# A change to a kernel

A Trainium2 kernel in Tile for eight cores. Each change is traced through the code before it is run; then its result is given, and at the end why.

## The inputs

From the reference program:

~~~python
kernel_name = 'mk_xattn_ffn_d2_seqx_r8_e258b0'
~~~

The reference program's inputs, by name, type and shape, before any split over the cores:

~~~text
x: bfloat16 [4, 256, 256]
ctx_1024: bfloat16 [4, 256, 128]
fside_BxS2xS2_0: bfloat16 [4, 256, 256]
L0_xattn_Wq: bfloat16 [128, 128]
L0_xattn_bq: bfloat16 [128]
L0_xattn_Wk: bfloat16 [128, 128]
L0_xattn_bk: bfloat16 [128]
L0_ffn_w_fc: bfloat16 [1024, 256]
L0_ffn_w_proj: bfloat16 [256, 1024]
L1_ffn_Wq: bfloat16 [256, 512]
L1_ffn_keys: bfloat16 [4, 128, 2, 64]
L1_ffn_e_down: bfloat16 [2048, 256]
L1_ffn_e_up: bfloat16 [2048, 256]
~~~

## The kernel

This version passes the check below.

~~~python
import numpy as np
import concourse.bass as bass
from concourse import mybir
F32 = mybir.dt.float32
BF = mybir.dt.bfloat16
F16 = mybir.dt.float16
I8 = mybir.dt.int8
U16 = mybir.dt.uint16
A = mybir.AluOpType
ACT = mybir.ActivationFunctionType
X = mybir.AxisListType.X
CORES = ("core_a", "core_b", "hbm")
BATCH = ("core_a", "core_b")
LN_EPS = 1e-5
EPS = 1e-6
R127 = float(np.float32(1.0 / 127.0))
def input_shard_spec():
    return {
        "x": (BATCH, "hbm", None),
        "ctx_1024": (BATCH, None, None),
        "fside_BxS2xS2_0": (BATCH, None, None),
        "L0_ffn_w_fc": (CORES, None),
        "L0_ffn_w_proj": (None, CORES),
    }
def fl(ap):
    return ap.rearrange("p a b -> p (a b)")
def kernel(tc, ins, outs):
    nc = tc.nc
    with nc.allow_low_precision(reason="16-bit operands, fp32 accumulation"), tc.tile_pool(
        name="sb", bufs=1
    ) as sb, tc.tile_pool(name="ps", bufs=1, space=bass.MemoryType.PSUM) as ps, tc.manual_schedule():
        body(tc, nc, ins, outs, sb, ps)
def body(tc, nc, ins, outs, sb, ps):
    V, S, P, T = nc.vector, nc.scalar, nc.gpsimd, nc.tensor
    def st(shape, dt, name):
        return sb.tile(shape, dt, name=name)
    cnt = [0]
    def pt(shape, dt=F32):
        cnt[0] += 1
        return ps.tile(shape, dt, name=f"p{cnt[0]}", tag="g", bufs=7)
    SH = np.linspace(0.4, 1.0, 16).astype(np.float32)
    cf = np.zeros((128, 176), np.float32)
    cf[:, 0:128] = np.eye(128)
    cf[:, 128:144] = SH * np.float32(0.5)
    cf[:, 144:160] = np.float32(1.0) / SH
    cf[:, 160:162] = -0.5
    cf[:, 162:164] = 0.5
    cf[:, 164:166] = -0.5
    for g in range(4):
        cf[32 * g:32 * g + 32, 168 + g] = 1.0
    cf[0:64, 172] = 1.0
    cf[64:128, 173] = 1.0
    ch = np.zeros((128, 256), np.float16)
    ch[:, 0:128] = np.eye(128)
    ch[:, 128 + 127] = 1.0
    ci = np.broadcast_to(np.repeat(np.arange(128), 8).astype(np.float16), (1, 1024))
    wns = [st([128, 2, 128], BF, f"wn{j}") for j in range(2)]
    nc.sync.dma_start(out=fl(wns[0][:]), in_=ins["L0_ffn_w_fc"][:, :])
    nc.scalar.dma_start(out=wns[1][:], in_=ins["L0_ffn_w_proj"][:, :].rearrange("(t p) h -> p t h", p=128))
    cF = st([128, 176], F32, "cF")
    nc.sync.dma_start(out=cF[:], in_=nc.inline_tensor(cf, name="cf")[:, :])
    x0 = st([128, 256], BF, "x0")
    nc.scalar.dma_start(out=x0[:], in_=ins["x"][0, :, :])
    wqk = st([128, 2, 128], BF, "wqk")
    nc.scalar.dma_start(out=wqk[:, 0, :], in_=ins["L0_xattn_Wq"][:, :])
    ctxn = st([128, 2, 128], BF, "ctxn")
    nc.sync.dma_start(out=ctxn[:], in_=ins["ctx_1024"][0, :, :].rearrange("(t p) c -> p t c", p=128))
    nc.scalar.dma_start(out=wqk[:, 1, :], in_=ins["L0_xattn_Wk"][:, :])
    bq = st([128, 1], BF, "bq")
    nc.sync.dma_start(out=bq[:], in_=ins["L0_xattn_bq"][:].unsqueeze(1))
    cH = st([128, 256], F16, "cH")
    nc.sync.dma_start(out=cH[:], in_=nc.inline_tensor(ch, name="ch")[:, :])
    fsn = st([128, 2, 256], BF, "fsn")
    nc.sync.dma_start(out=fsn[:], in_=ins["fside_BxS2xS2_0"][0, :, :].rearrange("(t p) c -> p t c", p=128))
    wqpT = st([128, 4, 256], BF, "wqpT")
    nc.sync.dma_start_transpose(out=wqpT[:], in_=ins["L1_ffn_Wq"][:, :])
    keyT = st([128, 1, 512], BF, "keyT")
    nc.sync.dma_start_transpose(
        out=keyT[:], in_=ins["L1_ffn_keys"][:, :, :, :].rearrange("h k s c -> (h k) (s c)")
    )
    fsT = st([128, 2, 256], BF, "fsT")
    nc.sync.dma_start_transpose(out=fsT[:], in_=ins["fside_BxS2xS2_0"][0, :, :])
    edT = st([128, 2, 2048], BF, "edT")
    nc.sync.dma_start_transpose(out=edT[:], in_=ins["L1_ffn_e_down"][:, :])
    eup = st([128, 16, 256], BF, "eup")
    nc.sync.dma_start(out=eup[:], in_=ins["L1_ffn_e_up"][:, :].rearrange("(i p) d -> p i d", p=128))
    iot = st([128, 128, 8], F16, "iot")
    nc.sync.dma_start(out=fl(iot[:]), in_=nc.inline_tensor(np.ascontiguousarray(ci), name="ci")[:, :].to_broadcast([128, 1024]))
    idf = cF[:, 0:128]
    half = cF[:, 128:144]
    invs = cF[:, 144:160]
    idh = cH[:, 0:128]
    e127 = cH[:, 128:256]
    pidv = nc.vector.partition_id()
    lo = nc.vector.snap((pidv // 2) * 2)
    def ln_stats(xin, nm, between=None):
        s6 = st([128, 6], F32, nm + "s6")
        V.bn_stats(out=s6[:], in_=xin)
        if between:
            between()
        mv = st([128, 2], F32, nm + "mv")
        V.bn_aggr(out=mv[:], in_=s6[:])
        rs = st([128, 1], F32, nm + "rs")
        ve = st([128, 1], F32, nm + "ve")
        V.tensor_scalar(out=ve[:], in0=mv[:, 1:2], scalar1=LN_EPS, scalar2=None, op0=A.add)
        P.tensor_tensor(out=rs[:], in0=ve[:], in1=cF[:, 160:161], op=A.pow)
        return mv, rs
    def ln_apply(xin, mv, rs, nm, dt):
        xn = st([128, 256], dt, nm + "xn")
        V.tensor_scalar(out=xn[:], in0=xin, scalar1=mv[:, 0:1], scalar2=rs[:], op0=A.subtract, op1=A.mult)
        return xn
    def tposeh(src, n):
        p = pt([128, n, 128], F16)
        for k in range(n):
            T.transpose(p[:, k, :], src[:, k * 128:(k + 1) * 128], idh)
        return p
    def bcast(dst, col):
        T.transpose(dst, col.to_broadcast([128, 128]), idf)
    wvs = [w[:].rearrange("p a (b e) -> p (a b) e", e=64) for w in wns]
    amax = st([128, 8], F32, "amax")
    for j in range(2):
        V.tensor_reduce(out=amax[:, 4 * j:4 * j + 4], in_=wvs[j], axis=X, op=A.max, apply_absolute_value=True)
    base = st([128, 8], F32, "base")
    V.tensor_scalar(out=base[:], in0=amax[:], scalar1=1e-8, scalar2=float(np.float32(1.0 / 15.0)),
                    op0=A.max, op1=A.mult)
    invb = st([128, 8], F32, "invb")
    V.reciprocal(invb[:], base[:])
    wf = st([128, 8, 64], F32, "wf")
    u = st([128, 512], F32, "u")
    wf2 = fl(wf[:])
    idb = st([128, 128], BF, "idb")
    for j in range(2):
        r = slice(4 * j, 4 * j + 4)
        V.tensor_tensor(out=wf[:, r], in0=wvs[j], in1=invb[:, r].unsqueeze(2).to_broadcast([128, 4, 64]), op=A.mult)
        pu = pt([128, 256])
        for k in range(2):
            T.transpose(pu[:, k * 128:(k + 1) * 128], wf2[:, (2 * j + k) * 128:(2 * j + k + 1) * 128], idf)
        S.activation(u[:, 256 * j:256 * j + 256], pu[:], ACT.Abs)
    V.tensor_copy(idb[:], idf)
    sel = st([128, 2], F16, "sel")
    V.tensor_copy(sel[:], cF[:, 172:174])
    mv0 = ln_stats(x0[:], "l0")
    xn0 = ln_apply(x0[:], *mv0, "l0", F16)
    err = ps.tile([128, 4, 2, 16], F32, name="err", tag="err", bufs=1)
    Q = {}
    def s0():
        Q["pa"] = pa = pt([128, 512])
        T.matmul(pa[:, 0:128], lhsT=wqk[:, 0, :], rhs=wqk[:, 1, :], start=True, stop=True)
        T.matmul(pa[:, 128:129], lhsT=wqk[:, 1, :], rhs=bq[:], start=True, stop=True)
        Q["pc"] = pc = pt([128, 256], BF)
        for k in range(2):
            T.transpose(pc[:, k * 128:(k + 1) * 128], ctxn[:, k, :], idb[:])
    def s1():
        pa = Q["pa"]
        Q["ctxT"] = ctxT = st([128, 256], BF, "ctxT")
        V.tensor_copy(ctxT[:], Q["pc"][:])
        Q["ahl"] = ahl = st([128, 2, 128], BF, "ahl")
        S.copy(ahl[:, 0, :], pa[:, 0:128])
        Q["beta"] = beta = st([128, 1], F32, "beta")
        V.tensor_copy(beta[:], pa[:, 128:129])
    def s2():
        V.tensor_tensor(out=Q["ahl"][:, 1, :], in0=Q["pa"][:, 0:128], in1=Q["ahl"][:, 0, :], op=A.subtract)
    def s3():
        Q["pp"] = pp = pt([128, 256])
        for k in range(2):
            T.matmul(pp[:], lhsT=Q["ahl"][:, k, :], rhs=Q["ctxT"][:], start=(k == 0), stop=(k == 1))
    def s4():
        Q["phl"] = phl = st([128, 2, 256], BF, "phl")
        S.activation(phl[:, 0, :], Q["pp"][:], ACT.Identity, bias=Q["beta"][:])
    def s5():
        V.scalar_tensor_tensor(out=Q["phl"][:, 1, :], in0=Q["pp"][:], scalar=Q["beta"][:], in1=Q["phl"][:, 0, :],
                               op0=A.add, op1=A.subtract)
    def s6():
        Q["pe"] = pe = [pt([128, 256]) for _ in range(2)]
        for mt in range(2):
            for k in range(2):
                T.matmul(pe[mt][:], lhsT=Q["phl"][:, k, mt * 128:(mt + 1) * 128], rhs=Q["ctxT"][:],
                         start=(k == 0), stop=(k == 1))
    nmax = st([128, 2], F32, "nmax")
    ex = st([128, 2, 256], F32, "ex")
    Q["ex"] = ex
    Q["sm"] = sm = st([128, 2], F32, "sm")
    def s7(mt):
        V.tensor_reduce(out=nmax[:, mt:mt + 1], in_=Q["pe"][mt][:], axis=X, op=A.max, negate=True)
        if mt == 0:
            Q["px0"] = tposeh(xn0, 2)
    def s8(mt):
        S.activation(ex[:, mt, :], Q["pe"][mt][:], ACT.Exp, bias=nmax[:, mt:mt + 1], accum_out=sm[:, mt:mt + 1])
    def s10():
        Q["att"] = att = st([128, 2, 256], F16, "att")
        for mt in range(2):
            S.activation(att[:, mt, :], Q["ex"][:, mt, :], ACT.Copy, scale=rsm[:, mt:mt + 1])
    def s11():
        Q["pat"] = pat = pt([128, 2, 256], F16)
        for nt in range(2):
            for mt in range(2):
                T.transpose(pat[:, nt, mt * 128:(mt + 1) * 128], Q["att"][:, mt, nt * 128:(nt + 1) * 128], idh)
    def s12():
        Q["attT"] = attT = st([128, 2, 256], F16, "attT")
        S.copy(fl(attT[:]), fl(Q["pat"][:]))
    def s13():
        Q["px"] = px = pt([128, 256])
        for nt in range(2):
            T.matmul(px[:], lhsT=Q["xn0T"][:, nt, :], rhs=Q["attT"][:, nt, :], start=(nt == 0), stop=(nt == 1))
    def s14():
        Q["x1"] = x1 = st([128, 256], F32, "x1")
        V.tensor_tensor(out=x1[:], in0=Q["px"][:], in1=x0[:], op=A.add)
    scr = [pt([128, 512])]
    wrm = fsn
    def warm(n, cols=512):
        for _ in range(n):
            T.matmul(scr[0][:, 0:cols], lhsT=idb[:], rhs=fl(wrm[:])[:, 0:cols], start=True, stop=True)
    early = {2: s1, 6: s4}
    late = {3: s2, 4: s3, 8: s5, 9: s6}
    s0()
    QB = 5
    for k in range(16):
        y = sb.tile([128, 512], F32, name="qy", tag="qy", bufs=QB)
        P.tensor_scalar(out=y[:], in0=u[:], scalar1=float(np.float32(1.0) / SH[k]), scalar2=192.5,
                        op0=A.mult, op1=A.add)
        hi = y[:].bitcast(BF).rearrange("p (n two) -> p n two", two=2)[:, :, 1]
        t = sb.tile([128, 512], F32, name="qt", tag="qt", bufs=QB)
        V.scalar_tensor_tensor(out=t[:], in0=hi, scalar=207.0, in1=y[:], op0=A.min, op1=A.subtract)
        if k in early:
            early[k]()
        e2 = sb.tile([128, 512], F16, name="qe", tag="qe", bufs=QB)
        if k == 11:
            Q["psq"] = (t, e2)
        else:
            S.activation(e2[:], t[:], ACT.Square, bias=half[:, k:k + 1], scale=float(SH[k]))
        if k in late:
            late[k]()
        if k == 11:
            continue
        for c in range(4):
            T.matmul(err[:, c, :, k], lhsT=e2[:, c * 128:(c + 1) * 128], rhs=sel[:], start=True, stop=True)
        if k >= 1:
            warm(5, 128)
    for mt in range(2):
        s7(mt)
        s8(mt)
    Q["xn0T"] = xn0T = st([128, 2, 128], F16, "xn0T")
    rsm = st([128, 2], F32, "rsm")
    V.reciprocal(rsm[:, 0:1], sm[:, 0:1])
    V.tensor_copy(fl(xn0T[:]), fl(Q["px0"][:]))
    V.reciprocal(rsm[:, 1:2], sm[:, 1:2])
    s10()
    t, e2 = Q["psq"]
    e1 = st([128, 512], F32, "e1")
    P.tensor_scalar(out=e1[:], in0=t[:], scalar1=float(SH[11]), scalar2=float(SH[11] * np.float32(0.5)),
                    op0=A.mult, op1=A.add)
    P.tensor_tensor(out=e2[:], in0=e1[:], in1=e1[:], op=A.mult)
    for c in range(4):
        T.matmul(err[:, c, :, 11], lhsT=e2[:, c * 128:(c + 1) * 128], rhs=sel[:], start=True, stop=True)
    everyA = st([128, 8, 256], F16, "everyA")
    everyB = st([128, 8, 256], F16, "everyB")
    axall = st([128, 8, 2], F32, "axall")
    aaall = st([128, 8, 1], F32, "aaall")
    oall = st([128, 8, 256], BF, "oall")
    with tc.collective(replica_groups=[list(range(8))],
                       shared_outs=[everyA[:], everyB[:], axall[:], aaall[:], oall[:]], sems=5) as cc:
        msk = st([128, 8, 16], F32, "msk")
        zi = st([128, 8, 64], I8, "zi")
        z = st([128, 8, 64], F32, "z")
        wdq = st([128, 4, 128], F16, "wdq")
        emin, ib, sc = [st([128, 8], F32, n) for n in ("emin", "ib", "sc")]
        ev = err[:].rearrange("p c h s -> p (c h) s")
        halves = (slice(0, 4), slice(4, 8))
        for r in halves:
            V.tensor_reduce(out=emin[:, r], in_=ev[:, r], axis=X, op=A.min)
        for r in halves:
            V.tensor_tensor(out=msk[:, r], in0=ev[:, r], in1=emin[:, r].unsqueeze(2).to_broadcast([128, 4, 16]),
                            op=A.is_le)
        warm(4, 128)
        for r in halves:
            V.tensor_tensor(out=msk[:, r], in0=msk[:, r], in1=invs.unsqueeze(1).to_broadcast([128, 4, 16]), op=A.mult)
        s11()
        s12()
        warm(7, 128)
        for r in halves:
            V.tensor_reduce(out=ib[:, r], in_=msk[:, r], axis=X, op=A.max)
        ws = [st([128, 256], F16, n) for n in ("wsA", "wsB")]
        def zz(r):
            V.tensor_tensor(out=z[:, r], in0=wf[:, r], in1=ib[:, r].unsqueeze(2).to_broadcast([128, 4, 64]), op=A.mult)
        def zq(r):
            V.tensor_scalar(out=zi[:, r], in0=z[:, r], scalar1=15.0, scalar2=-15.0, op0=A.min, op1=A.max)
        def zd(j):
            r = halves[j]
            V.tensor_tensor(out=fl(wdq[:, 2 * j:2 * j + 2]).rearrange("p (b e) -> p b e", e=64), in0=zi[:, r],
                            in1=sc[:, r].unsqueeze(2).to_broadcast([128, 4, 64]), op=A.mult)
            pw = pt([128, 2, 128], F16)
            for k in range(2):
                T.transpose(pw[:, k, :], wdq[:, 2 * j + k, :], idh)
            S.copy(ws[j][:], fl(pw[:]))
        zz(halves[0])
        V.reciprocal(sc[:], ib[:])
        zq(halves[0])
        V.tensor_tensor(out=sc[:], in0=sc[:], in1=base[:], op=A.mult)
        s13()
        zd(0)
        warm(6, 128)
        zz(halves[1])
        s14()
        cc.remote_dma_broadcast_einops(everyA[:], ws[0][:], remote_sem=cc.sems[0], repeat="R p f -> S p R f")
        x1 = Q["x1"]
        zq(halves[1])
        mv1 = ln_stats(x1[:], "l1", lambda: zd(1))
        warm(6, 128)
        S.preload_act_table(ACT.Silu)
        cc.remote_dma_broadcast_einops(everyB[:], ws[1][:], remote_sem=cc.sems[4], repeat="R p f -> S p R f")
        scr[0] = ps.tile([128, 512], F32, name="scr", tag="err", bufs=1)
        km = st([128, 2, 2, 512], F16, "km")
        def keyproj(dt, s):
            pk = pt([128, 512])
            for h in range(4):
                T.matmul(pk[:, h * 128:(h + 1) * 128],
                         lhsT=wqpT[s * 64:(s + 1) * 64, h, dt * 128:(dt + 1) * 128],
                         rhs=keyT[s * 64:(s + 1) * 64, 0, h * 128:(h + 1) * 128], start=True, stop=True)
            return pk
        pks = [keyproj(dt, 0) for dt in range(2)]
        raw = st([128, 3], F32, "raw")
        xn1 = ln_apply(x1[:], *mv1, "l1", F16)
        px1 = tposeh(xn1, 2)
        warm(6, 128)
        xn1T = st([128, 2, 128], F16, "xn1T")
        V.tensor_copy(fl(xn1T[:]), fl(px1[:]))
        V.tensor_reduce(out=raw[:, 2:3], in_=Q["ctxT"][:], axis=X, op=A.max, apply_absolute_value=True)
        V.tensor_reduce(out=raw[:, 0:2], in_=fsT[:], axis=X, op=A.max, apply_absolute_value=True)
        V.tensor_scalar(out=raw[:], in0=raw[:], scalar1=EPS, scalar2=None, op0=A.max)
        V.reciprocal(raw[:], raw[:])
        cc.wait_inc(cc.sems[0], 16, acquire=[everyA[:]])
        h2 = st([128, 8, 128], F16, "h2")
        phs = []
        for g in range(4):
            ph = pt([128, 2, 128])
            for j in range(2):
                for dt in range(2):
                    T.matmul(ph[:, j, :], lhsT=everyA[:, g * 2 + j, dt * 128:(dt + 1) * 128],
                             rhs=xn1T[:, dt, :], start=(dt == 0), stop=(dt == 1))
            hr = st([128, 2, 128], F32, f"hr{g}")
            S.activation(hr[:], ph[:], ACT.Relu)
            if g == 1:
                P.tensor_tensor(out=h2[:, g * 2:g * 2 + 2, :], in0=hr[:], in1=hr[:], op=A.mult)
            else:
                V.scalar_tensor_tensor(out=h2[:, g * 2:g * 2 + 2, :], in0=ph[:], scalar=0.0, in1=hr[:],
                                       op0=A.max, op1=A.mult)
        cc.wait_inc(cc.sems[4], 16, acquire=[everyB[:]])
        py = pt([128, 256])
        jo = (0, 1, 4, 5, 2, 3, 6, 7)
        for j in jo:
            T.matmul(py[:], lhsT=h2[:, j, :], rhs=everyB[:, j, :], start=(j == jo[0]), stop=(j == jo[-1]))
        for dt in range(2):
            S.copy(km[:, dt, 0, :], pks[dt][:])
        fsa = st([128, 2, 256], BF, "fsa")
        S.activation(fsa[:], fsn[:], ACT.Abs)
        cta = st([128, 2, 128], BF, "cta")
        S.activation(cta[:], ctxn[:], ACT.Abs)
        for dt in range(2):
            pk = keyproj(dt, 1)
            S.copy(km[:, dt, 1, :], pk[:])
        warm(3)
        x2 = st([128, 256], F32, "x2")
        V.tensor_tensor(out=x2[:], in0=py[:], in1=x1[:], op=A.add)
        mv2 = ln_stats(x2[:], "l2")
        xn2 = ln_apply(x2[:], *mv2, "l2", F32)
        pxT = pt([128, 2, 128])
        for k in range(2):
            T.transpose(pxT[:, k, :], xn2[:, k * 128:(k + 1) * 128], idf)
        warm(6)
        axs = st([128, 2], F32, "axs")
        V.tensor_reduce(out=axs[:], in_=pxT[:], axis=X, op=A.max, apply_absolute_value=True)
        cc.remote_dma_broadcast_einops(axall[:], axs[:], remote_sem=cc.sems[1], repeat="R p f -> S p R f")
        xa = st([128, 256], F32, "xa")
        S.activation(xa[:], xn2[:], ACT.Abs)
        xT = st([128, 2, 128], F32, "xT")
        S.copy(fl(xT[:]), fl(pxT[:]))
        cc.wait_inc(cc.sems[1], 16, acquire=[axall[:]])
        def smooth(allr, rawc, n, nm):
            a0 = fl(allr[:, bass.ds(lo, 1), :])
            a1 = fl(allr[:, bass.ds(lo + 1, 1), :])
            ax = st([128, n], F32, nm + "ax")
            V.scalar_tensor_tensor(out=ax[:], in0=a0, scalar=EPS, in1=a1, op0=A.max, op1=A.max)
            rt = st([128, n], F32, nm + "rt")
            for k in range(n):
                V.tensor_scalar(out=rt[:, k:k + 1], in0=ax[:, k:k + 1], scalar1=raw[:, rawc + k:rawc + k + 1],
                                scalar2=EPS * EPS, op0=A.mult, op1=A.max)
            s2 = st([128, n], F32, nm + "s2")
            P.tensor_tensor(out=s2[:], in0=rt[:], in1=cF[:, 162:162 + n], op=A.pow)
            si = st([128, n], F32, nm + "si")
            V.reciprocal(si[:], s2[:])
            Ri, Rs = pt([128, n, 128]), pt([128, n, 128])
            for k in range(n):
                bcast(Rs[:, k, :], s2[:, k:k + 1])
            for k in range(n):
                bcast(Ri[:, k, :], si[:, k:k + 1])
            return s2, si, fl(Ri[:]), fl(Rs[:])
        def rowmax(am, i, src, R, n, nm):
            jk = st([128, n], F32, f"{nm}jk{i}")
            V.tensor_tensor_reduce(out=jk[:], in0=src, in1=R, scale=1.0, scalar=0.0, op0=A.mult, op1=A.max,
                                   accum_out=am[:, i:i + 1])
        def scale_of(am2, am, sl):
            V.tensor_scalar(out=am2[:, sl], in0=am[:, sl], scalar1=EPS, scalar2=R127, op0=A.max, op1=A.mult)
        s2a, sia, R1i, R1s = smooth(axall, 0, 2, "r1")
        warm(3)
        am, am2, inv1 = [st([128, 3], F32, n) for n in ("q1am", "q1am2", "q1inv")]
        xi = st([128, 2, 128], I8, "xi")
        wi = st([128, 2, 256], I8, "wi")
        xqT = st([128, 2, 128], BF, "xqT")
        wqT = st([128, 2, 256], BF, "wqT")
        R3 = st([128, 128], F32, "R3")
        Bx, Bxs, Bw = pt([128, 128]), pt([128, 128]), pt([128, 2, 128])
        def xstt(dt):
            V.scalar_tensor_tensor(out=xi[:, dt, :], in0=xT[:, dt, :], scalar=sia[:, dt:dt + 1], in1=Bx[:],
                                   op0=A.mult, op1=A.mult)
        rowmax(am, 1, fsa[:, 0, :], R1s, 256, "q1")
        rowmax(am, 2, fsa[:, 1, :], R1s, 256, "q1")
        scale_of(am2, am, slice(1, 3))
        rowmax(am, 0, xa[:], R1i, 256, "q1")
        V.reciprocal(inv1[:, 1:3], am2[:, 1:3])
        for i in range(2):
            bcast(Bw[:, i, :], inv1[:, 1 + i:2 + i])
        scale_of(am2, am, slice(0, 1))
        def wstt(dt):
            V.scalar_tensor_tensor(out=wi[:, dt, :], in0=fsT[:, dt, :], scalar=s2a[:, dt:dt + 1], in1=fl(Bw[:]),
                                   op0=A.mult, op1=A.mult)
            S.copy(wqT[:, dt, :], wi[:, dt, :])
        wstt(0)
        V.reciprocal(inv1[:, 0:1], am2[:, 0:1])
        bcast(Bx[:], inv1[:, 0:1])
        bcast(Bxs[:], am2[:, 0:1])
        warm(2)
        wstt(1)
        xstt(0)
        xstt(1)
        S.copy(R3[:], Bxs[:])
        S.copy(fl(xqT[:]), fl(xi[:]))
        pg, pu2 = pt([128, 128]), pt([128, 128])
        for dt in range(2):
            for w, p in ((0, pg), (1, pu2)):
                T.matmul(p[:], lhsT=wqT[:, dt, w * 128:(w + 1) * 128], rhs=xqT[:, dt, :],
                         start=(dt == 0), stop=(dt == 1))
            if dt == 0:
                warm(1, 128)
        warm(2)
        gs = st([128, 128], F32, "gs")
        V.scalar_tensor_tensor(out=gs[:], in0=pg[:], scalar=am2[:, 1:2], in1=R3[:], op0=A.mult, op1=A.mult)
        sg = st([128, 128], F32, "sg")
        S.activation(sg[:], gs[:], ACT.Silu)
        us = st([128, 128], F32, "us")
        V.scalar_tensor_tensor(out=us[:], in0=pu2[:], scalar=am2[:, 2:3], in1=R3[:], op0=A.mult, op1=A.mult)
        aT = st([128, 128], F32, "aT")
        V.tensor_tensor(out=aT[:], in0=us[:], in1=sg[:], op=A.mult)
        aas = st([128, 1], F32, "aas")
        V.tensor_reduce(out=aas[:], in_=aT[:], axis=X, op=A.max, apply_absolute_value=True)
        cc.remote_dma_broadcast_einops(aaall[:], aas[:], remote_sem=cc.sems[2], repeat="R p f -> S p R f")
        pa2 = pt([128, 128])
        T.transpose(pa2[:], aT[:], idf)
        warm(4)
        aa = st([128, 128], F32, "aa")
        S.activation(aa[:], pa2[:], ACT.Abs)
        cc.wait_inc(cc.sems[2], 16, acquire=[aaall[:]])
        s2b, sib, R2i, R2s = smooth(aaall, 2, 1, "r2")
        warm(3)
        bm, bm2, inv2 = [st([128, 3], F32, n) for n in ("q2am", "q2am2", "q2inv")]
        ai = st([128, 128], I8, "ai")
        ci8 = st([128, 256], I8, "ci8")
        aqT = st([128, 128], BF, "aqT")
        cqT = st([128, 256], BF, "cqT")
        W3 = st([128, 256], F32, "W3")
        Ba, Bc, Bcs = pt([128, 128]), pt([128, 2, 128]), pt([128, 2, 128])
        rowmax(bm, 1, cta[:, 0, :], R2s, 128, "q2")
        rowmax(bm, 2, cta[:, 1, :], R2s, 128, "q2")
        scale_of(bm2, bm, slice(1, 3))
        rowmax(bm, 0, aa[:], R2i, 128, "q2")
        V.reciprocal(inv2[:, 1:3], bm2[:, 1:3])
        for i in range(2):
            bcast(Bc[:, i, :], inv2[:, 1 + i:2 + i])
        scale_of(bm2, bm, slice(0, 1))
        V.scalar_tensor_tensor(out=ci8[:], in0=Q["ctxT"][:], scalar=s2b[:], in1=fl(Bc[:]), op0=A.mult, op1=A.mult)
        S.copy(cqT[:], ci8[:])
        V.reciprocal(inv2[:, 0:1], bm2[:, 0:1])
        bcast(Ba[:], inv2[:, 0:1])
        for i in range(2):
            bcast(Bcs[:, i, :], bm2[:, 1 + i:2 + i])
        V.scalar_tensor_tensor(out=ai[:], in0=aT[:], scalar=sib[:], in1=Ba[:], op0=A.mult, op1=A.mult)
        S.copy(aqT[:], ai[:])
        S.copy(W3[:], fl(Bcs[:]))
        warm(2)
        pd = pt([128, 256])
        T.matmul(pd[:], lhsT=aqT[:], rhs=cqT[:], start=True, stop=True)
        warm(6)
        x3 = st([128, 256], F32, "x3")
        V.scalar_tensor_tensor(out=x3[:], in0=pd[:], scalar=bm2[:, 0:1], in1=W3[:], op0=A.mult, op1=A.mult)
        V.tensor_tensor(out=x3[:], in0=x3[:], in1=x2[:], op=A.add)
        vbd = [st([128, 16, 4, 16], F16, f"vbd{i}") for i in range(2)]
        for v in vbd:
            P.memset(v[:], 0.0)
        mv3 = ln_stats(x3[:], "l3")
        xn3 = ln_apply(x3[:], *mv3, "l3", F16)
        px3 = tposeh(xn3, 2)
        xn3T = st([128, 2, 128], F16, "xn3T")
        V.tensor_copy(fl(xn3T[:]), fl(px3[:]))
        psim = [pt([128, 512]) for _ in range(2)]
        for s in (1, 0):
            for dt in range(2):
                T.matmul(psim[s][:], lhsT=xn3T[:, dt, :], rhs=km[:, dt, s, :], start=(dt == 0), stop=(dt == 1))
        s1c = st([128, 4, 16], F32, "s1c")
        S.copy(s1c[:], psim[0][:].rearrange("p (h k) -> p h k", h=4)[:, :, 0:16])
        sil = st([128, 16, 128], F16, "sil")
        for g in range(4):
            phd = pt([128, 4, 128])
            for j in range(4):
                for dt in range(2):
                    i1 = g * 4 + j
                    T.matmul(phd[:, j, :], lhsT=edT[:, dt, i1 * 128:(i1 + 1) * 128], rhs=xn3T[:, dt, :],
                             start=(dt == 0), stop=(dt == 1))
            S.activation(sil[:, g * 4:(g + 1) * 4, :], phd[:], ACT.Silu)
        warm(9)
        t2 = st([128, 4, 8], F32, "t2")
        t1 = st([128, 4, 8], F32, "t1")
        i2 = st([128, 4, 8], U16, "i2")
        for h in range(4):
            V.max(out=t2[:, h, :], in_=psim[1][:, h * 128:(h + 1) * 128])
        for h in range(4):
            V.max_index(out=i2[:, h, :], in_max=t2[:, h, :], in_values=psim[1][:, h * 128:(h + 1) * 128])
        for h in range(4):
            V.max(out=t1[:, h, :], in_=psim[0][:, h * 128:(h + 1) * 128])
        al = st([128, 4, 8, 8], F32, "al")
        V.tensor_tensor(out=al[:], in0=t1[:].unsqueeze(3).to_broadcast([128, 4, 8, 8]),
                        in1=t2[:].unsqueeze(2).to_broadcast([128, 4, 8, 8]), op=A.add)
        i2T = st([128, 32], U16, "i2T")
        V.transpose(out=i2T[:], in_=fl(i2[:]))
        vs = st([128, 16, 4, 8], F32, "vs")
        P.tensor_tensor(
            out=vs[:], in0=s1c[:].rearrange("p h k -> p k h").unsqueeze(3).to_broadcast([128, 16, 4, 8]),
            in1=t2[:].unsqueeze(1).to_broadcast([128, 16, 4, 8]), op=A.add)
        top = st([128, 4, 8], F32, "top")
        for h in range(4):
            V.max(out=top[:, h, :], in_=al[:, h].rearrange("p a b -> p (a b)"))
        thr = st([128, 4], F32, "thr")
        V.tensor_scalar(out=thr[:], in0=top[:, :, 7], scalar1=0.0, scalar2=None, op0=A.max)
        vv = st([128, 16, 4, 8], F16, "vv")
        sums = st([128, 5], F32, "sums")
        rl = st([128, 32], F32, "rl")
        V.tensor_scalar(out=rl[:], in0=fl(top[:]), scalar1=0.0, scalar2=0.0, op0=A.max, op1=A.add,
                        accum_out=sums[:, 4:5])
        for h in range(4):
            V.scalar_tensor_tensor(out=vv[:, :, h, :], in0=vs[:, :, h, :], scalar=thr[:, h:h + 1],
                                   in1=vs[:, :, h, :], op0=A.is_ge, op1=A.mult, accum_out=sums[:, h:h + 1])
        for _ in range(8):
            T.matmul(scr[0][:], lhsT=idh, rhs=vv[:].rearrange("p a b c -> p (a b c)"), start=True, stop=True)
        nex = st([128, 2], F32, "nex")
        V.tensor_reduce(out=nex[:, 0:1], in_=sums[:, 0:4], axis=X, op=A.add, negate=True)
        vT = st([128, 32, 16], F16, "vT")
        V.transpose(out=vT[:].rearrange("p t i -> p i t"), in_=vv[:].rearrange("p a b c -> p a (b c)"))
        V.tensor_tensor(out=nex[:, 1:2], in0=sums[:, 4:5], in1=nex[:, 0:1], op=A.add)
        for i in range(2):
            for g, eng in ((0, V), (1, S), (2, S), (3, V)):
                r = slice(32 * g, 32 * g + 32)
                (eng.copy if eng is S else eng.tensor_copy)(vbd[i][r, :, g, :], vT[r, 16 * i:16 * i + 16, :])
        dg = st([128, 128], F16, "dg")
        S.activation(dg[:], idh, ACT.Copy, scale=nex[:, 1:2])
        ohs = []
        for q in range(4):
            oh = st([128, 128, 8], F16, f"oh{q}")
            ohs.append(oh)
            V.tensor_tensor(out=oh[:], in0=iot[:], in1=i2T[:, 8 * q:8 * q + 8].unsqueeze(1).to_broadcast([128, 128, 8]),
                            op=A.is_equal)
        G = st([128, 16, 128], F16, "G")
        Gv = G[:].rearrange("p i (g t) -> p g i t", g=4)
        Sv = sil[:].rearrange("p i (g t) -> p g i t", g=4)
        Dv = dg[:].rearrange("p (g t) -> p g t", g=4)
        for q in range(4):
            qs = slice(q * 8, (q + 1) * 8)
            pW = pt([128, 4, 16, 8])
            pWf = pW[:].rearrange("p g i t -> p (g i) t")
            for j in range(8):
                tl = q * 8 + j
                T.matmul(pWf[:, :, j], lhsT=ohs[q][:, :, j], rhs=fl(vbd[tl // 16][:, tl % 16]),
                         start=(j == 0), stop=False, skip_group_check=True)
            T.matmul(pW[:, :, 15], lhsT=e127, rhs=Dv[:, :, qs], start=False, stop=True, skip_group_check=True)
            wc = st([128, 4, 16, 8], F16, f"wc{q}")
            S.copy(wc[:], pW[:])
            warm(1 if q < 3 else 4, 256)
            V.tensor_tensor(out=Gv[:, :, :, qs], in0=wc[:], in1=Sv[:, :, :, qs], op=A.mult)
        po = pt([128, 256])
        for i1 in range(16):
            T.matmul(po[:], lhsT=G[:, i1, :], rhs=eup[:, i1, :], start=(i1 == 0), stop=(i1 == 15))
        ob = st([128, 256], BF, "ob")
        V.tensor_tensor(out=ob[:], in0=po[:], in1=x3[:], op=A.add)
        cc.remote_dma_broadcast_einops(oall[:], ob[:], remote_sem=cc.sems[3], repeat="R p f -> S p R f")
        cc.wait_inc(cc.sems[3], 16, acquire=[oall[:]])
    nc.sync.dma_start(out=outs[0][:, :, :].rearrange("b (h p) d -> p (b h) d", p=128), in_=oall[:])
~~~

## The check

Each version is built for the chip and then run in the instruction-level simulator with its race detector on. The run must end, and the outputs must be finite and agree with the reference within bounds. A version can fail by a data race, a semaphore race, a deadlock, NaN or inf, wrong values, a read of memory that it has not written, or a refusal by the build. The simulator fills memory that was never written with NaN and refuses most reads of bytes that still belong to an earlier tile. Tile gives a tile its slot at its first write; tiles of one tag take their slots in the order in which the code first writes them, while other ready work may be reordered; a deadlock over slots is found when the kernel is built. The race detector takes semaphore waits and drains, with what follows from them, as order. Queue order serves between TensorE's matmuls and transposes, except in the row-tile case below; on another engine it does not order a compute instruction's write after an earlier compute instruction's read, whatever the distance. It also counts as data races, when nothing orders them, two engines on one PSUM bank and 32-partition quadrant, reads included; two matmuls from different row tiles of one tiling mode into one bank and quadrant; and two Pool instructions in which different Q7 cores both read or both write the same 16 partitions, the cores being counted from each operand's start partition. A wait on an engine's compute instruction covers its earlier compute instructions. Most reads of SBUF or PSUM bytes last written under another tensor's name are refused, padding included.

## Change 1, to the kernel above

~~~diff
--- before.py
+++ after.py
@@ -1,6 +1,7 @@
 import numpy as np
 import concourse.bass as bass
 from concourse import mybir
+from concourse.libnrt import ArmIdentity, get_dma_mask_from_physical
 F32 = mybir.dt.float32
 BF = mybir.dt.bfloat16
 F16 = mybir.dt.float16
@@ -24,6 +25,16 @@
     }
 def fl(ap):
     return ap.rearrange("p a b -> p (a b)")
+def send_to_rank0(tc, cc, sem, dst, src):
+    for arm in tc.SwitchCoreId([mybir.EngineType.Pool], n=256):
+        rank = arm.logical % 8
+        chip = int(arm) - int(arm) % 8
+        zero = next(a for a in (ArmIdentity(chip + i, n=256) for i in range(8)) if a.logical == arm.logical - rank)
+        cc.remote_dma(dst[:, rank, :], src[:], remote_sem=sem, pid=zero.pa.pnc, routing_id=zero.pa.rid,
+                      dma_engine_mask=get_dma_mask_from_physical(arm.pa.phys, zero.pa.phys))
+        if rank:
+            for _ in range(6):
+                cc.remote_sem_update(sem, pid=arm.pa.pnc, routing_id=arm.pa.rid, dma_engine_mask=0xFFFF)
 def kernel(tc, ins, outs):
     nc = tc.nc
     with nc.allow_low_precision(reason="16-bit operands, fp32 accumulation"), tc.tile_pool(
@@ -588,6 +599,6 @@
             T.matmul(po[:], lhsT=G[:, i1, :], rhs=eup[:, i1, :], start=(i1 == 0), stop=(i1 == 15))
         ob = st([128, 256], BF, "ob")
         V.tensor_tensor(out=ob[:], in0=po[:], in1=x3[:], op=A.add)
-        cc.remote_dma_broadcast_einops(oall[:], ob[:], remote_sem=cc.sems[3], repeat="R p f -> S p R f")
-        cc.wait_inc(cc.sems[3], 16, acquire=[oall[:]])
+        send_to_rank0(tc, cc, cc.sems[3], oall, ob)
+        cc.wait_inc(cc.sems[3], 96, acquire=[oall[:]])
     nc.sync.dma_start(out=outs[0][:, :, :].rearrange("b (h p) d -> p (b h) d", p=128), in_=oall[:])
~~~

### Trace

1. The hunks in order.
 - Hunk 1 imports `ArmIdentity` and `get_dma_mask_from_physical`.
 - Hunk 2 adds `send_to_rank0`: a Pool switch over 256 core identities. Each arm issues one `cc.remote_dma` into `dst[:, rank, :]` and, for a nonzero rank, six `cc.remote_sem_update` calls.
 - Hunk 3 replaces the last broadcast of `ob` into `oall` with `send_to_rank0(tc, cc, cc.sems[3], oall, ob)`, and raises the wait on `cc.sems[3]` from 16 to 96. The output DMA that reads `oall[:]` is unchanged. No PSUM bank, pool tag or tile size changes.

2. Shapes first. `oall` is [128, 8, 256] BF, so `dst[:, rank, :]` is [128, 256] BF, 512 bytes per partition. `src[:]` is `ob`, [128, 256] BF. Both are SBUF, dtypes agree, and `rank = arm.logical % 8` stays in 0..7. No address leaves the tile. No tile is added, so space does not change.

3. Which core receives? For logical 0, `rank` is 0 and `arm.logical - rank` is 0, so `zero` is the arm on the same chip with logical 0. For logical 3, `rank` is 3 and the wanted logical is again 0. For logical 7 it is 0 again. The search runs over `chip + i`, i = 0..7, where `chip` is a physical multiple of 8; it holds the wanted logical core if the chip's eight arms carry one logical group of eight. The definition of `ArmIdentity` is left out, so this is taken from the form of the code. In every arm the target is `zero.pa.pnc`, so all eight data writes land on rank 0.

4. What was written on rank 0? Eight senders write slots 0, 1, ..., 7 of `oall`, each 256 columns. Rank 0 writes its own slot 0 through a DMA to itself. The full 8 × 256 columns are covered once each, with no overlap between senders.

5. Does 96 fit on rank 0? The old broadcast had eight senders and a wait of 16, so each sender counted 2 at each receiver. Now each sender's count depends on the engines in `get_dma_mask_from_physical(arm.pa.phys, zero.pa.phys)`. The Trainium skill's DMA engines page says each participating engine posts its own +1 after its data, and that only the full count means that all has landed. Eight masks must then sum to 96. Sixteen engines from the four cores of one die and eight from the four of the other would give 64 + 32 = 96. The mask function is left out, so the sum cannot be proved; a smaller sum would hang, a larger one would let the wait pass early.

6. Does 96 fit on ranks 1 to 7? No data sender targets them. The loop `for _ in range(6)` issues six updates to the core itself with mask `0xFFFF`; at one per engine that is 6 × 16 = 96. Partial values are 16, 32, ..., 80, then 96 after the sixth, and all six are needed. The wait on these cores is met. Agreement between this certain number and the constant in the wait suggests that the mask sum was worked out to match, so a hang is not the leading suspicion.

7. Are producer and consumer of `ob` ordered? `V.tensor_tensor(out=ob[:], ...)` writes it, then the Pool switch reads it as a DMA source. Tile tracks that dependence through `src[:]`, as it did for the broadcast. `ob` has no later writer, so no write can overtake the outgoing read.

8. Could the sends reach rank 0 while its `oall` is still busy? `oall` is listed in `shared_outs` and nothing touches it before these sends. The only reader is the final `nc.sync.dma_start`, after the wait with `acquire=[oall[:]]`. That orders the read on rank 0, provided the total is exactly 96.

9. Does the semaphore meet other traffic? `cc.sems[3]` served only the replaced broadcast; `everyA`, `everyB`, `axall` and `aaall` use sems 0, 4, 1 and 2. It is waited on once. The six updates are only on nonzero ranks and target the core itself, so rank 0's count is not mixed with dummy increments.

10. Who writes `oall` on ranks 1 to 7? The removed line, `cc.remote_dma_broadcast_einops(oall[:], ob[:], ...)`, was the writer on every receiving core. Its replacement always names `zero`. The six self-updates carry a semaphore and no data. No memset of `oall` exists; the tile is created by `oall = st([128, 8, 256], BF, "oall")` and appears elsewhere only in `shared_outs`, the send, the acquire and the output DMA.

11. Is the output DMA guarded by rank? `nc.sync.dma_start(out=outs[0]..., in_=oall[:])` stands outside the switch, so ranks 1 to 7 run it too. For rank 3 all 8 × 256 columns per partition, including slot 3 where its own result would have gone, are bytes that nothing on that core wrote. The acquire orders the access but moves no bytes. The simulator holds NaN there, and the rule against reading unwritten memory applies to this read. Only a check that looks at rank 0's output alone and does not object to a copy of unwritten bytes would let it through; the printed lines do not show which cores' outputs are compared.

12. Weighing. The unwritten read on seven cores occurs on every schedule once their waits are met. NaN in those seven outputs is the same fault seen one step later. A mask sum other than 96 is a possibility without a printed line behind it. Rank 0 itself should produce right values. The forecast is a failure by reading `oall` where it was never written, with a real chance of passing if only rank 0 counts.

Verdict before the run: it reads memory that it has not written, or goes out of bounds (chance of passing: 39 in 100).

### Result

The version read memory that it had not written, or went out of bounds.

~~~text
concourse.bass_interp.WorkerFailure: Worker process crashed during simulation: 2 (exit code 1), 3 (exit code 1), 4 (exit code 1), 5 (exit code 1), 6 (exit code 1), 7 (exit code 1), 8 (exit code 1)
Worker 2 raised RuntimeError: Attempt to read data for sbuf tensor oall_449 (id: 96) accessed memory that's uninitialized
(The other workers' errors are in this exception's `raised`, and on stderr.)
~~~

## Why change 1 failed

Another version passed the same check. Against the failing version:

~~~diff
--- before.py
+++ after.py
@@ -102,6 +102,8 @@
     invs = cF[:, 144:160]
     idh = cH[:, 0:128]
     e127 = cH[:, 128:256]
+    oall = st([128, 8, 256], BF, "oall")
+    P.memset(oall[:], 0.0)
     pidv = nc.vector.partition_id()
     lo = nc.vector.snap((pidv // 2) * 2)
     def ln_stats(xin, nm, between=None):
@@ -267,7 +269,6 @@
     everyB = st([128, 8, 256], F16, "everyB")
     axall = st([128, 8, 2], F32, "axall")
     aaall = st([128, 8, 1], F32, "aaall")
-    oall = st([128, 8, 256], BF, "oall")
     with tc.collective(replica_groups=[list(range(8))],
                        shared_outs=[everyA[:], everyB[:], axall[:], aaall[:], oall[:]], sems=5) as cc:
         msk = st([128, 8, 16], F32, "msk")
~~~

The removed broadcast made every core a sender to every core, so each core's `oall` was filled by its peers. In `send_to_rank0` every arm's data goes to `pid=zero.pa.pnc`, so only rank 0's `oall` is written. A core with nonzero rank gives itself only semaphore counts: six `cc.remote_sem_update` calls with mask `0xFFFF`, by the passing count 6 × 16 = 96. That meets `cc.wait_inc(cc.sems[3], 96, acquire=[oall[:]])`, which orders the later read but moves no bytes. The unguarded `nc.sync.dma_start(... in_=oall[:])` then reads a tile that nothing on that core wrote. The message fits: workers 2 to 8, seven of eight, crashed, and worker 2 names `oall_449` as uninitialized.

The repair allocates `oall` early and adds `P.memset(oall[:], 0.0)`; the second hunk only drops the old allocation. The read becomes defined on all cores. Ranks 1 to 7 then write zeros to their output copies, so this supplies defined filler, not their results; that it passed suggests that those copies are not held against the reference.

The deciding rule, refusal of unwritten reads, comes from the message. What the same read would return on a chip is not shown here, and whether anyone uses those seven outputs is not printed.

The trace in hindsight. The forecast was right, and step 11 decided it, on step 10's finding that `oall` has no local writer on ranks 1 to 7. The recounts hold: eight slots of 256 columns, 512 bytes per partition, and 6 × 16 = 96. Steps 3 and 5 rested on left-out lines: the core map and the mask sizes. The 64 + 32 split in step 5 was a guess. The passing version keeps the same sends and the wait of 96, so the doubt over a total other than 96 is settled for the simulator; the split itself stays unshown. Step 11's doubt whether such a copy is tolerated is settled: it is refused on worker 2, the one of the seven crashed workers whose error is printed.

To carry over. When a broadcast to all cores becomes a send to one, check on every other core who now writes the receive buffer before each read that still runs there; a satisfied semaphore count is no proof of data.
